# Cross-attention, rotary self-attention and capacity-limited expert layer over 1024 tokens

A Trainium2 kernel in raw Bass, and a series of changes to it. Each change is traced through the code, then its result is given.

The kernel first normalises `x` and projects the queries, then runs pipelined steps over 16 batches: the first two and the last ones are unrolled and a `Fori` covers the pairs between. In a step the PE projects one batch's context into keys and values while it scores the batch before; the scalar engine takes exponentials, the vector and Pool engines form low-order parts in `plow`, and the PE accumulates weighted values in `ps_out`, which the scalar engine copies to `osb2`. A second loop over 8 tiles of 128 tokens does the output projection, self-attention, gating and the expert products through the single PSUM tensor `ps_tile`. The engines are ordered only by hand-written semaphores with counted targets; `wait` turns a step number into a target, both for unrolled steps and for the loop.

## The inputs

The reference program's inputs, by name, type and shape:

~~~text
x: float32 [16, 64, 256]
ctx_1024: float32 [16, 1601, 256]
L0_xattn_Wq: float32 [256, 256]
L0_xattn_bq: float32 [256]
L0_xattn_Wk: float32 [256, 256]
L0_xattn_bk: float32 [256]
L0_xattn_Wv: float32 [256, 256]
L0_xattn_bv: float32 [256]
L0_xattn_Wo: float32 [256, 256]
L0_xattn_bo: float32 [256]
L0_attn_Wqkv: float32 [256, 768]
L0_attn_bqkv: float32 [768]
L0_attn_Wout: float32 [256, 256]
L0_attn_bout: float32 [256]
L0_ffn_wg: float32 [256, 8]
L0_ffn_W: float32 [8, 256, 256]
L0_ffn_b: float32 [8, 256]
~~~

## The kernel

This version passes the check below. Parts that the changes do not touch are left out, as marked.

~~~python
import numpy as np
import concourse.bass as bass
from concourse import mybir
from contextlib import ExitStack
P = 128
D = 256
KT = D // P
HEADS = 16
DH = D // HEADS
B = 16
SQ = 64
SK = 1601
NCH = -(-SK // P)
SKP = SK + SK % 2
LAST = SK - (NCH - 1) * P
HP = HEADS // 2
TILES = B * SQ // P
E = 8
CAP = B * SQ // E
EPS = 1e-5
VW = 66
OW = 65
NPAR = 4
NSB = 3
C_ID, C_TRI, C_MASK, C_J, C_DESC, C_ROPE = 0, 128, 256, 264, 266, 274
NCONST = C_ROPE + 2 * DH
NPIECE = -(-SK // 512)
KUNITS = KT * NPIECE
VUNITS = -(-NCH // 2)
MUNITS = HP * NPIECE
NF = KUNITS + VUNITS + MUNITS + 2
F_V, F_M, F_S = KUNITS, KUNITS + VUNITS, KUNITS + VUNITS + MUNITS
SLOTS = [list(range(2 * k, 2 * k + 2)) for k in range(4)]
_m = F_M
for _k in range(4, NCH):
    _take = 3 if _k < 8 else 4
    SLOTS.append(([F_V + _k - 4] if _k - 4 < VUNITS else []) + list(range(_m, _m + _take)))
    _m += _take
SLOTS[-1] += [F_S, F_S + 1]
GPS_CHUNKS = [7, 8, 9, 10, 11, 12]
DVE_CHUNKS = [k for k in range(NCH) if k not in GPS_CHUNKS]
def piece(n):
    return n * 512, min(512, SK - n * 512)
def keys_of(k):
    return k * P, (P if k < NCH - 1 else LAST)
ONES2 = float(np.array([0x3F803F80], np.uint32).view(np.float32)[0])
class Step:
    def __init__(self, i, u):
        self.i, self.u, self.par = i, u, u % 2
        self.front = i is not None or u < B
        self.attend = i is not None or 1 <= u <= B
        self.tail = i is not None or u >= 2
    def at(self, n, c):
        return n * self.u + c if self.i is None else self.i * (2 * n) + (n * self.u + c)
    def half(self, c):
        return self.u // 2 + c if self.i is None else self.i + (self.u // 2 + c)
def wait(eng, sem, step, n, c):
    if step.i is None and n * step.u + c <= 0:
        return
    assert n * step.u + c >= 0
    eng.wait_ge(sem, step.at(n, c))
def run_steps(eng, emit, upto, last):
    emit(Step(None, 0))
    emit(Step(None, 1))
    with eng.Fori(0, (upto - 2) // 2) as i:
        emit(Step(i, 2))
        emit(Step(i, 3))
    for u in range(upto, last):
        emit(Step(None, u))
def last_use(k, slots_now, slots_before):
    for j in range(k - 1, -1, -1):
        if slots_now[j] == slots_now[k]:
            return j
    n = len(slots_before)
    for j in range(n - 1, -1, -1):
        if slots_before[j] == slots_now[k]:
            return j - n
    raise ValueError(k)
POS = {f: n for n, f in enumerate(f for slot in SLOTS for f in slot)}
F_BANK = [n % 2 for n in range(NF)]
V_READ = POS[F_M - 1] + 1
S_BANK = [h % NSB for h in range(2 * NCH)]
P_SLOT = [[(k + par) % NPAR for k in range(NCH)] for par in range(2)]
F_PREV = [last_use(f, F_BANK, F_BANK) for f in range(NF)]
S_PREV = [last_use(h, S_BANK, S_BANK) for h in range(2 * NCH)]
P_PREV = [[last_use(k, P_SLOT[par], P_SLOT[1 - par]) for k in range(NCH)] for par in range(2)]
def build(nc, x, ctxT, wqT, wkT, wvT, bqk, woT, wqkv, wout, brows, wg, weT, be, consts, out):
    f32, bf16 = mybir.dt.float32, mybir.dt.bfloat16
    ALU, ACT, AX = mybir.AluOpType, mybir.ActivationFunctionType, mybir.AxisListType
    ctx = ExitStack()
    with ctx:
        def sb(name, shape, dt=f32):
            return ctx.enter_context(nc.sbuf_tensor(name, shape, dt))
        def sem(name):
            return ctx.enter_context(nc.semaphore(name))
# ... lines 96 to 100 left out
        ones_f = sb("ones_f", [P, P])
        half_neg = sb("half_neg", [P, TILES])
        x_all = sb("x_all", [P, TILES * D])
        att_all = sb("att_all", [P, TILES * D])
        cbuf = [sb(f"cbuf{p}", [P, KT, SK]) for p in range(2)]
        clow = [sb(f"clow{p}", [P, KT, SK], bf16) for p in range(2)]
# ... lines 107 to 136 left out
        q_dram = [nc.dram_tensor(f"q_parts{n}", [B, P, KT, P], bf16, kind="Internal").ap() for n in range(2)]
# ... lines 138 to 165 left out
        ps_front = ctx.enter_context(nc.psum_tensor("ps_front", [P, 2, 512], f32))
        ps_score = ctx.enter_context(nc.psum_tensor("ps_score", [P, NSB, 512], f32))
        ps_out = ctx.enter_context(nc.psum_tensor("ps_out", [P, 2, 512], f32))
        ps_tile = ctx.enter_context(nc.psum_tensor("ps_tile", [P, 512], f32))
        ld_x, ld_c, ld_w, ld_wq, ld_b, ld_t, ld_e = (
            sem(n) for n in ("ld_x", "ld_c", "ld_w", "ld_wq", "ld_b", "ld_t", "ld_e"))
        ones_set, chain0, ve0_rdy, rs0_rdy = (sem(n) for n in ("ones_set", "chain0", "ve0_rdy", "rs0_rdy"))
        fills_set = sem("fills_set")
        h0_rdy, h0T_ps, h0T_rdy, q_ps, q_rdy, qbd_rdy, q_sent, w_rdy = (
            sem(n) for n in ("h0_rdy", "h0T_ps", "h0T_rdy", "q_ps", "q_rdy", "qbd_rdy", "q_sent", "w_rdy"))
# ... lines 176 to 182 left out
        plow_dve, plow_gps = sem("plow_dve"), sem("plow_gps")
        out_copied, out_summed, att_done = sem("out_copied"), sem("out_summed"), sem("att_done")
        ev = {n: sem("t_" + n) for n in (
            "att_b", "attT_ps", "attT", "o_ps", "xb", "x1", "st1", "ag1", "ve1", "rs1",
            "h1", "h1T_ps", "h1T", "qk_ps", "qk", "v_ps", "v", "rotA", "rotB", "rot",
            "rT_ps", "rT", "kbd", "s_ps0", "s_ps1", "smax0", "smax1", "sub0", "sub1", "sexp",
            "ssum", "srec", "pT_ps0", "pT_ps1", "pT0", "pT1", "pv_ps", "att2", "att2T_ps", "att2T",
            "w_ps", "x1b", "x2", "st2", "ag2", "ve2", "rs2", "h2", "h2T_ps", "h2T",
            "lg_ps", "lg", "lmax", "lneg", "eqd", "eqm", "mask", "ex", "gate", "loc_ps",
            "keep", "cum", "wgt", "wT_ps", "wT", "b_ps", "y0", "y", "out",
            "e_ps0", "e_ps1", "e_ps2", "e_ps3")}
        y_step = sem("t_y_step")
        block = ctx.enter_context(nc.Block())
        def c_high(par, k, n0, n):
            return cbuf[par][:, k, :].bitcast(bf16)[:, 2 * n0 + 1:2 * (n0 + n):2]
        def p_high(slot, c0, n):
            return prob[slot][:, :].bitcast(bf16)[:, 2 * c0 + 1:2 * (c0 + n):2]
        @block.sync
        def _(sp):
            sp.dma_start(x_all[:, :].rearrange("p (t d) -> p t d", t=TILES),
                         x.rearrange("(t p) d -> p t d", p=P)).then_inc(ld_x, 16)
            sp.dma_start(wq_sb, wqT.rearrange("(k p) n -> p k n", p=P)).then_inc(ld_wq, 16)
            sp.dma_start(cbuf[0][:, :, :], ctxT[0].rearrange("(k p) n -> p k n", p=P)).then_inc(c_loaded[0], 16)
            def steps(step):
                par = step.par
                now, nxt = step.at(1, 0), step.at(1, 2)
                wait(sp, score_done, step, 2 * NCH, -2 * NCH)
                sp.wait_ge(q_sent, 32)
                for g, n in enumerate((0, 0, 1)):
                    src = q_dram[n][bass.ds(now, 1)] if step.i is not None else q_dram[n][step.u:step.u + 1]
                    for r in range(4):
                        sp.dma_start(qstack[par][32 * g:32 * g + 32, :, :]
                                     .rearrange("p (t r) c -> p r t c", r=4)[:, r],
                                     src[0, 32 * r:32 * r + 32]).then_inc(q_loaded, 16)
                for t in range(KT):
                    wait(sp, front_free, step, NF, NPIECE * (t + 1))
                    for g, src in enumerate((khigh, klow, khigh)):
                        for r in range(4):
                            sp.dma_start(kstack[par][32 * g:32 * g + 32, 4 * t + r, 0:SK],
                                         src[32 * r:32 * r + 32, t, :]).then_inc(k_stacked[t], 16)
                if step.i is not None or step.u + 2 < B:
                    wait(sp, front_done, step, NF, V_READ)
                    src = ctxT[nxt] if step.i is None else ctxT[bass.ds(nxt, 1)][0]
                    sp.dma_start(cbuf[par][:, :, :], src.rearrange("(k p) n -> p k n", p=P))\
                        .then_inc(c_loaded[par], 16)
            sp.wait_ge(q_ps, 4)
            sp.dma_start(cbuf[1][:, :, :], ctxT[1].rearrange("(k p) n -> p k n", p=P)).then_inc(c_loaded[1], 16)
            sp.wait_ge(qbd_rdy, 4)
            sp.dma_start(q_dram[0].rearrange("b p t c -> p b t c"), qbd_hi).then_inc(q_sent, 16)
            sp.dma_start(q_dram[1].rearrange("b p t c -> p b t c"), qbd_lo).then_inc(q_sent, 16)
            sp.wait_ge(q_sent, 32)
            run_steps(sp, steps, B - 2, B)
            sp.wait_ge(front_done, NF * (B - 1) + V_READ)
            for k in range(KT):
                sp.dma_start(we_sb[k].rearrange("p (e n) -> p e n", e=E),
                             weT.rearrange("e (k p) n -> k p e n", p=P)[k]).then_inc(ld_e, 16)
            with sp.Fori(0, TILES) as tile:
                row = sp.snap(tile * P)
                sp.wait_ge(ev["y"], tile + 1)
                sp.wait_ge(ld_x, 16)
                sp.dma_start(out[bass.ds(row, P), :], y[:, :]).then_inc(ev["out"], 16)
            sp.wait_ge(ev["out"], 16 * TILES)
        @block.gpsimd
        def _(pool):
            nc.gpsimd.memset(ones_f[:, :], 1.0).then_inc(ones_set, 1)
            nc.gpsimd.memset(half_neg[:, :], -0.5).then_inc(ones_set, 1)
            pool.dma_start(cst[:, :], consts).then_inc(ld_c, 16)
            pool.dma_start(w_f[0][:, :, :], wkT.rearrange("(k p) n -> p k n", p=P)).then_inc(ld_w, 16)
            pool.dma_start(w_f[1][:, :, :], wvT.rearrange("(k p) n -> p k n", p=P)).then_inc(ld_w, 16)
            pool.dma_start(bcol[:, :, :], bqk).then_inc(ld_b, 16)
            pool.dma_start(wo_sb[:, :, :], woT.rearrange("(k p) n -> p k n", p=P)).then_inc(ld_t, 16)
            pool.dma_start(wqkv_sb[:, :, :], wqkv.rearrange("(k p) n -> p k n", p=P)).then_inc(ld_t, 16)
            pool.dma_start(wout_sb[:, :, :], wout.rearrange("(k p) n -> p k n", p=P)).then_inc(ld_t, 16)
            pool.dma_start(wg_sb[:, :, :], wg.rearrange("(k p) n -> p k n", p=P)).then_inc(ld_t, 16)
            pool.dma_start(be_sb[:, :], be).then_inc(ld_t, 16)
            pool.dma_start(brow[:, :, :].rearrange("p a n -> p (a n)"), brows.partition_broadcast(P)).then_inc(ld_t, 16)
            pool.wait_ge(ones_set, 2)
            pool.wait_ge(ve0_rdy, 1)
            nc.gpsimd.tensor_tensor(rs0[:, :], ve0[:, :], half_neg[:, :], ALU.pow).then_inc(rs0_rdy, 1)
            def low_context(step, par):
                for k in range(KT):
                    for a, n in ((0, 801), (801, 800)):
                        nc.gpsimd.tensor_tensor(clow[par][:, k, a:a + n], cbuf[par][:, k, a:a + n],
                                                c_high(par, k, a, n), ALU.subtract).then_inc(clow_done, 1)
            pool.wait_ge(c_loaded[0], 16)
            low_context(None, 0)
            def steps(step):
                par = step.par
                if step.i is not None or step.u + 1 < B:
                    pool.wait_ge(c_loaded[1 - par], ctx_value(step))
                    wait(pool, front_done, step, NF, -NF + V_READ)
                    low_context(step, 1 - par)
                if step.attend:
                    b = 1 - par
                    for k in GPS_CHUNKS:
                        _, n = keys_of(k)
                        slot = P_SLOT[b][k]
                        wait(pool, exp_done, step, 2 * NCH, 2 * k + 2 - 2 * NCH)
                        wait(pool, pv_done, step, NCH, P_PREV[b][k] + 1 - NCH)
                        nc.gpsimd.tensor_tensor(plow[slot][0:n, :], prob[slot][0:n, :], p_high(slot, 0, HP * P)[0:n],
                                                ALU.subtract).then_inc(plow_gps, 1)
            def ctx_value(step):
                if step.i is None:
                    return 16 * ((step.u + 1) // 2 + 1)
                return step.i * 16 + 16 * ((step.u + 1) // 2 + 1)
            run_steps(pool, steps, B - 2, B + 2)
            with pool.Fori(0, TILES) as tile:
                for n in range(2):
                    pool.wait_ge(ev[("ve1", "ve2")[n]], tile + 1)
                    nc.gpsimd.tensor_tensor(rs[:, n:n + 1], ve[:, n:n + 1], half_neg[:, 0:1], ALU.pow)\
                        .then_inc(ev[("rs1", "rs2")[n]], 1)
        @block.tensor
        def _(pe):
            pe.wait_ge(ld_c, 16)
            for t in range(TILES):
                pe.wait_ge(h0_rdy, t + 1)
                if t >= 2:
# ... lines 300 to 304 left out
            pe.wait_ge(ld_wq, 16)
            pe.wait_ge(h0T_rdy, TILES)
            for o in range(KT):
                for half in range(2):
                    for k, hT in enumerate((h0T, h0T2)):
                        mm = nc.tensor.matmul(ps_score[:, half, :] if o == 0 else ps_out[:, half, :],
                                              wq_sb[:, k, o * P:(o + 1) * P], hT[:, half * 512:half * 512 + 512],
                                              start=(k == 0), stop=(k == KT - 1))
                    mm.then_inc(q_ps, 1)
            pe.wait_ge(w_rdy, 4)
            def front_unit(step, f):
# ... lines 316 to 318 left out
                if f < F_V:
# ... lines 320 to 322 left out
                    for j, (w, c, k) in enumerate(terms):
                        rhs = clow[par][:, k, n0:n0 + nn] if c else c_high(par, k, n0, nn)
                        mm = nc.tensor.matmul(bank[:, 0:nn], w[0][:, k, t * P:(t + 1) * P], rhs,
                                              start=(j == 0), stop=(j == len(terms) - 1))
                elif f < F_M:
                    for a, c in enumerate(range(2 * (f - F_V), min(2 * (f - F_V) + 2, NCH))):
                        n0, nn = keys_of(c)
                        terms = [(w, hi, k) for k in range(KT) for w, hi in ((w_hi, 1), (w_lo, 1), (w_hi, 0))]
                        for j, (w, hi, k) in enumerate(terms):
                            lhs = c_high(par, k, n0, nn) if hi else clow[par][:, k, n0:n0 + nn]
                            mm = nc.tensor.matmul(bank[0:nn, a * D:(a + 1) * D], lhs, w[1][:, k, :],
                                                  start=(j == 0), stop=(j == len(terms) - 1))
                elif f < F_S:
# ... lines 336 to 340 left out
                    mm = nc.tensor.matmul(bank[:, 0:nn], qstack[par][0:96, hp, :], kstack[par][0:96, hp, n0:n0 + nn],
                                          start=True, stop=True)
                else:
                    wait(pe, shift_ready, step, 1, 1)
                    for j in range(4):
# ... lines 346 to 349 left out
            def score_half(step, h):
                k, e = divmod(h, 2)
                n0, nn = keys_of(k)
                par = 1 - step.par
                wait(pe, exp_done, step, 2 * NCH, S_PREV[h] + 1 - 2 * NCH)
                for j in range(4):
                    hp = 4 * e + j
                    mm = nc.tensor.matmul(ps_score[0:nn, S_BANK[h], j * P:(j + 1) * P],
                                          kstack[par][0:98, hp, n0:n0 + nn], qstack[par][0:98, hp, :],
                                          start=True, stop=True)
                mm.then_inc(score_done, 1)
            def weigh(step, k, back):
# ... lines 362 to 364 left out
                if k in GPS_CHUNKS:
                    wait(pe, plow_gps, step, len(GPS_CHUNKS), GPS_CHUNKS.index(k) + 1 - back * len(GPS_CHUNKS))
                else:
                    wait(pe, plow_dve, step, len(DVE_CHUNKS), DVE_CHUNKS.index(k) + 1 - back * len(DVE_CHUNKS))
                if k == 0:
                    wait(pe, out_copied, step, 1, -back)
                for hp in range(HP):
                    o = ps_out[:, hp // 4, (hp % 4) * OW:(hp % 4 + 1) * OW]
                    for part in range(2):
                        lhs = plow[slot][0:nn, hp * P:(hp + 1) * P] if part else p_high(slot, hp * P, P)[0:nn]
                        mm = nc.tensor.matmul(o, lhs, vstack[b][0:nn, k, hp, 0:OW],
                                              start=(k == 0 and part == 0 and hp % 4 == 0),
                                              stop=(k == NCH - 1 and part == 1 and hp % 4 == 3),
                                              skip_group_check=True)
                mm.then_inc(pv_done, 1)
            def steps(step):
                for k in range(NCH):
                    if k >= 2 and step.attend:
                        weigh(step, k - 2, 1)
                    if k < 2 and step.tail:
                        weigh(step, NCH - 2 + k, 2)
                    if step.attend:
                        if k == 0:
                            if step.i is None and step.u == 1:
                                pe.wait_ge(fills_set, 7)
                            wait(pe, front_free, step, NF, 0)
                        score_half(step, 2 * k)
                        score_half(step, 2 * k + 1)
                    if step.front:
                        if k == 0:
                            pe.wait_ge(c_loaded[step.par], step.half(1) * 16)
                            wait(pe, clow_done, step, 4, 4)
                        for f in SLOTS[k]:
                            front_unit(step, f)
            run_steps(pe, steps, B, B + 2)
            def transposes(src, n, need, free, done, tile):
                pe.wait_ge(ev[need], tile + 1)
                if free is not None:
                    pe.wait_ge(ev[free[0]], tile + free[1])
                for j in range(n):
                    mm = nc.tensor.transpose(ps_tile[:, j * P:(j + 1) * P], src[:, j * P:(j + 1) * P], ident)
                mm.then_inc(ev[done], 1)
            def product(lhsT, rhs, n, need, free, done, tile):
                pe.wait_ge(ev[need], tile + 1)
                if free is not None:
                    pe.wait_ge(ev[free], tile + 1)
                for k in range(KT):
                    mm = nc.tensor.matmul(ps_tile[:, 0:n], lhsT[:, k, :], rhs(k), start=(k == 0), stop=(k == KT - 1))
                mm.then_inc(ev[done], 1)
            pe.wait_ge(ld_t, 16 * 6)
            pe.wait_ge(ld_e, 16 * KT)
            pe.wait_ge(ones_set, 2)
            with pe.Fori(0, TILES) as tile:
                transposes(att_b, 2, "att_b", ("y", 0), "attT_ps", tile)
                product(attT, lambda k: wo_sb[:, k, :], D, "attT", None, "o_ps", tile)
                transposes(h1, 2, "h1", None, "h1T_ps", tile)
                product(h1T, lambda k: wqkv_sb[:, k, 0:2 * D], 2 * D, "h1T", None, "qk_ps", tile)
                product(h1T, lambda k: wqkv_sb[:, k, 2 * D:3 * D], D, "qk", None, "v_ps", tile)
                transposes(rot, 4, "rot", ("v", 1), "rT_ps", tile)
                for g in range(2):
                    pe.wait_ge(ev["kbd"], tile + 1)
                    if g == 1:
                        pe.wait_ge(ev["sub0"], tile + 1)
                    for b in range(2):
                        mm = nc.tensor.matmul(ps_tile[64 * b:64 * b + 64, :], qkT[:, g, 64 * b:64 * b + 64], kbd[:, g, b, :],
                                              start=True, stop=True)
                    mm.then_inc(ev[f"s_ps{g}"], 1)
                for g in range(2):
                    transposes(sc[:, g, :], 4, "sexp", ("sub1", 1) if g == 0 else ("pT0", 1), f"pT_ps{g}", tile)
                pe.wait_ge(ev["pT1"], tile + 1)
                for hp in range(HP):
                    for b in range(2):
                        mm = nc.tensor.matmul(ps_tile[64 * b:64 * b + 64, hp * 32:(hp + 1) * 32],
                                              pT[:, hp, 64 * b:64 * b + 64],
                                              vbd[b][:, hp, :, :].rearrange("p j d -> p (j d)"), start=True, stop=True)
                mm.then_inc(ev["pv_ps"], 1)
                transposes(att2, 2, "att2", None, "att2T_ps", tile)
                product(att2T, lambda k: wout_sb[:, k, :], D, "att2T", None, "w_ps", tile)
                transposes(h2, 2, "h2", None, "h2T_ps", tile)
                product(h2T, lambda k: wg_sb[:, k, :], E, "h2T", None, "lg_ps", tile)
                pe.wait_ge(ev["mask"], tile + 1)
                pe.wait_ge(ev["cum"], tile)
                nc.tensor.matmul(ps_tile[:, 0:E], tri, mask[:, :], start=True, stop=False)
                nc.tensor.matmul(ps_tile[:, 0:E], ones_f[:, :], cum[:, :], start=False, stop=True).then_inc(ev["loc_ps"], 1)
                pe.wait_ge(ev["wgt"], tile + 1)
                nc.tensor.transpose(ps_tile[0:E, 0:P], wgt[:, :], ident).then_inc(ev["wT_ps"], 1)
                pe.wait_ge(ev["wT"], tile + 1)
                nc.tensor.matmul(ps_tile[:, 0:D], wT[:, :], be_sb[:, :], start=True, stop=True).then_inc(ev["b_ps"], 1)
                for n in range(E // 2):
                    if n == 0:
                        pe.wait_ge(ev["y0"], tile + 1)
                    else:
                        pe.wait_ge(y_step, tile * E + 2 * n)
                    for k in range(KT):
# ... lines 459 to 461 left out
        @block.scalar
        def _(act):
            for t in range(TILES):
                act.wait_ge(h0T_ps, t + 1)
                for k, hT in enumerate((h0T, h0T2)):
                    cp = nc.scalar.copy(hT[:, t * P:(t + 1) * P], ps_front[:, t % 2, k * P:(k + 1) * P])
                cp.then_inc(h0T_rdy, 1)
            def steps(step):
                par = step.par
                for k in range(NCH):
                    if k == 2 and step.tail:
                        wait(act, pv_done, step, NCH, -NCH)
                        wait(act, att_done, step, 2, -4)
                        nc.scalar.copy(osb2[:, :, :], ps_out[:, :, 0:4 * OW]).then_inc(out_copied, 1)
                    if step.attend:
                        b = 1 - par
                        _, nn = keys_of(k)
                        slot = P_SLOT[b][k]
                        for e in range(2):
                            h = 2 * k + e
                            wait(act, score_done, step, 2 * NCH, h + 1 - 2 * NCH)
                            if e == 0:
                                wait(act, pv_done, step, NCH, P_PREV[b][k] + 1 - NCH)
                            nc.scalar.activation(prob[slot][0:nn, e * 512:e * 512 + 512],
                                                 ps_score[0:nn, S_BANK[h], :], ACT.Exp).then_inc(exp_done, 1)
                    if step.front:
                        for f in SLOTS[k]:
                            if f >= F_M and f < F_S:
                                continue
                            wait(act, front_done, step, NF, POS[f] + 1)
                            bank = ps_front[:, F_BANK[POS[f]], :]
                            if f < F_V:
                                t, n = divmod(f, NPIECE)
                                n0, nn = piece(n)
                                if n == 0:
                                    wait(act, k_stacked[t], step, 192, 0)
                                nc.scalar.activation(khigh[:, t, n0:n0 + nn], bank[:, 0:nn], ACT.Identity,
                                                     bias=bcol[:, 1, t:t + 1]).then_inc(high_done, 1)
                            elif f < F_M:
                                c0 = 2 * (f - F_V)
                                nch = min(2, NCH - c0)
                                rows = P if c0 + nch < NCH else LAST
                                if f == F_V:
                                    wait(act, pv_done, step, NCH, -NCH)
                                nc.scalar.copy(vstack[par][0:rows, c0:c0 + nch, :, 0:32],
                                               bank[0:rows, 0:nch * D].rearrange("p (c h d) -> p c h d", c=nch, h=HP))\
                                    .then_inc(high_done, 1)
                            else:
                                h0_ = 4 * (f - F_S)
                                nc.scalar.copy(qstack[par][96:98, h0_:h0_ + 4, :],
                                               bank[96:98, :].rearrange("p (h c) -> p h c", h=4)).then_inc(front_free, 1)
            run_steps(act, steps, B, B + 2)
            def evacuate(dst, n, need, done, tile):
                act.wait_ge(ev[need], tile + 1)
                nc.scalar.copy(dst, ps_tile[:, 0:n]).then_inc(ev[done], 1)
            flat = lambda a: a[:, :, :].rearrange("p a b -> p (a b)")
            with act.Fori(0, TILES) as tile:
                evacuate(flat(attT), D, "attT_ps", "attT", tile)
                evacuate(flat(h1T), D, "h1T_ps", "h1T", tile)
                evacuate(flat(qkT), 2 * D, "rT_ps", "rT", tile)
                for g in range(2):
                    act.wait_ge(ev[f"sub{g}"], tile + 1)
                    nc.scalar.activation(sc[:, g, :], sc[:, g, :], ACT.Exp).then_inc(ev["sexp"], 1) if g == 1 else \
                        nc.scalar.activation(sc[:, g, :], sc[:, g, :], ACT.Exp)
                for g in range(2):
                    evacuate(flat(pT)[:, g * 512:(g + 1) * 512], 512, f"pT_ps{g}", f"pT{g}", tile)
                evacuate(flat(att2T), D, "att2T_ps", "att2T", tile)
                evacuate(flat(h2T), D, "h2T_ps", "h2T", tile)
                act.wait_ge(ev["lneg"], tile + 1)
                nc.scalar.activation(ex[:, :], lg[:, :], ACT.Exp, bias=one1[:, 1:2], accum_out=one1[:, 2:3])\
                    .then_inc(ev["ex"], 1)
                act.wait_ge(ev["wT_ps"], tile + 1)
                nc.scalar.copy(wT[:, :], ps_tile[0:E, 0:P]).then_inc(ev["wT"], 1)
        @block.vector
        def _(dve):
            count = [0]
            def link(ins):
                count[0] += 1
                ins.then_inc(chain0, 1)
                dve.wait_ge(chain0, count[0])
            nc.vector.memset(kstack[0][96:98, :, :].rearrange("p a n -> p (a n)").bitcast(f32), ONES2).then_inc(fills_set, 1)
            for p in range(2):
                nc.vector.memset(vstack[p][:, :, :, 64:66], 1.0).then_inc(fills_set, 1)
            dve.wait_ge(ld_x, 16)
            for t in range(TILES):
                st = nc.vector.bn_stats(st0[:, t, :], x_all[:, t * D:(t + 1) * D])
            link(st)
            for t in range(TILES):
                ag = nc.vector.bn_aggr(mv0[:, t, :], st0[:, t, :])
            link(ag)
# ... lines 552 to 556 left out
            dve.wait_ge(rs0_rdy, 1)
            for t in range(TILES):
                if t >= 4:
                    dve.wait_ge(h0T_ps, t - 3)
# ... lines 561 to 569 left out
            for o in range(KT):
                for half in range(2):
                    dve.wait_ge(q_ps, 2 * o + half + 1)
                    last = nc.vector.tensor_scalar(
                        qT[o][:, half * 512:half * 512 + 512], ps_score[:, half, :] if o == 0 else ps_out[:, half, :],
                        DH ** -0.5, bq4[:, o:o + 1], ALU.mult, ALU.add)
            link(last)
# ... lines 577 to 579 left out
            for o in range(KT):
                last = nc.vector.tensor_tensor(qlo[o][:, :], qT[o][:, :], qhi[o][:, :], ALU.subtract)
            link(last)
            for o in range(KT):
                for src, dst in ((qhi[o], qbd_hi), (qlo[o], qbd_lo)):
                    for j in range(2):
                        last = nc.vector.tensor_scalar(dst[:, :, o, j * SQ:(j + 1) * SQ],
                                                       src[:, :].rearrange("p (b q) -> p b q", b=B), jmask[:, j:j + 1], None,
                                                       ALU.mult)
                    last.then_inc(qbd_rdy, 1)
            dve.wait_ge(q_sent, 32)
            nc.vector.memset(kstack[1][96:98, :, :].rearrange("p a n -> p (a n)").bitcast(f32), ONES2).then_inc(fills_set, 1)
            nc.vector.memset(cum[:, :], 0.0).then_inc(fills_set, 1)
            for b in range(2):
                nc.vector.memset(vbd[b][:, :, :, :], 0.0).then_inc(fills_set, 1)
            def low_prob(step, k):
                b = 1 - step.par
                _, nn = keys_of(k)
                slot = P_SLOT[b][k]
                wait(dve, exp_done, step, 2 * NCH, 2 * k + 2 - 2 * NCH)
                wait(dve, pv_done, step, NCH, P_PREV[b][k] + 1 - NCH)
                nc.vector.tensor_tensor(plow[slot][0:nn, :], prob[slot][0:nn, :], p_high(slot, 0, HP * P)[0:nn],
                                        ALU.subtract).then_inc(plow_dve, 1)
            def steps(step):
                par = step.par
                for k in range(NCH):
                    if step.attend and k >= 1 and k - 1 in DVE_CHUNKS:
                        low_prob(step, k - 1)
                    if k == 3 and step.tail:
# ... lines 609 to 615 left out
                        for j in range(2):
                            half = slice(64 * j, 64 * j + 64)
                            dst = att_all[rows, bass.ds(col, D)] if step.i is not None else att_all[rows, col:col + D]
                            nc.vector.tensor_tensor(
                                dst.rearrange("p (h j d) -> p h j d", h=HP, j=2)[:, :, j, :],
                                osum[half, :, j * DH:(j + 1) * DH],
                                orec[half, :].unsqueeze(2).to_broadcast([64, HP, DH]), ALU.mult).then_inc(att_done, 1)
                    if step.front:
                        for f in SLOTS[k]:
# ... lines 625 to 637 left out
                            elif f < F_M:
                                c0 = 2 * (f - F_V)
                                nch = min(2, NCH - c0)
                                rows = P if c0 + nch < NCH else LAST
                                v = vstack[par][0:rows, c0:c0 + nch, :, :]
                                nc.vector.tensor_tensor(v[:, :, :, 32:64],
# ... lines 644 to 659 left out
            def tt(out_, a, b, op, done, tile, need=(), back=False):
                for n in need:
                    dve.wait_ge(ev[n], tile + 1)
                nc.vector.tensor_tensor(out_, a, b, op).then_inc(ev[done], 1)
            def normalise(n, src, dst, src_ev, tile, between):
                a = n + 1
                dve.wait_ge(ev[src_ev], tile + 1)
                nc.vector.bn_stats(stats[:, n, :], src[:, :]).then_inc(ev[f"st{a}"], 1)
                dve.wait_ge(ev[f"st{a}"], tile + 1)
                between()
                nc.vector.bn_aggr(mv[:, n, :], stats[:, n, :]).then_inc(ev[f"ag{a}"], 1)
                dve.wait_ge(ev[f"ag{a}"], tile + 1)
                nc.vector.tensor_scalar_add(ve[:, n:n + 1], mv[:, n, 1:2], EPS).then_inc(ev[f"ve{a}"], 1)
                dve.wait_ge(ev[f"rs{a}"], tile + 1)
                nc.vector.tensor_scalar(dst[:, :], src[:, :], mv[:, n, 0:1], rs[:, n:n + 1], ALU.subtract, ALU.mult)\
                    .then_inc(ev[f"h{a}"], 1)
            dve.wait_ge(ld_t, 16 * 6)
            dve.wait_ge(att_done, 2 * B)
            with dve.Fori(0, TILES) as tile:
                col = tile * D
                tt(att_b[:, :], att_all[:, bass.ds(col, D)], brow[:, 0, :], ALU.add, "att_b", tile)
                tt(xb[:, :], x_all[:, bass.ds(col, D)], brow[:, 1, :], ALU.add, "xb", tile)
                tt(x1[:, :], ps_tile[:, 0:D], xb[:, :], ALU.add, "x1", tile, ("o_ps", "xb"))
# ... lines 683 to 737 left out
                dve.wait_ge(ev["eqm"], tile + 1)
                nc.vector.tensor_scalar(mask[:, :], desc, one1[:, 3:4], None, ALU.is_equal).then_inc(ev["mask"], 1)
                dve.wait_ge(ev["ex"], tile + 1)
                nc.vector.reciprocal(one1[:, 4:5], one1[:, 2:3]).then_inc(ev["gate"], 1)
                dve.wait_ge(ev["loc_ps"], tile + 1)
                dve.wait_ge(ev["mask"], tile + 1)
                nc.vector.scalar_tensor_tensor(keep[:, :], ps_tile[:, 0:E], float(CAP), mask[:, :], ALU.is_lt, ALU.mult)\
                    .then_inc(ev["keep"], 1)
                tt(cum[:, :], cum[:, :], mask[:, :], ALU.add, "cum", tile)
                dve.wait_ge(ev["keep"], tile + 1)
                dve.wait_ge(ev["gate"], tile + 1)
                nc.vector.tensor_scalar(wgt[:, :], keep[:, :], one1[:, 4:5], None, ALU.mult).then_inc(ev["wgt"], 1)
                dve.wait_ge(ev["out"], tile * 16)
                tt(y[:, :], ps_tile[:, 0:D], x2[:, :], ALU.add, "y0", tile, ("b_ps",))
                dve.wait_ge(ev["y0"], tile + 1)
                for n in range(E):
                    if n % 2 == 0:
                        dve.wait_ge(ev[f"e_ps{n // 2}"], tile + 1)
                    if n:
                        dve.wait_ge(y_step, tile * E + n)
                    last = nc.vector.scalar_tensor_tensor(y[:, :], ps_tile[:, (n % 2) * D:(n % 2 + 1) * D], wgt[:, n:n + 1],
                                                          y[:, :], ALU.mult, ALU.add).then_inc(y_step, 1)
                dve.wait_ge(y_step, tile * E + E)
                nc.vector.tensor_copy(one1[:, 5:6], y[:, 0:1]).then_inc(ev["y"], 1)
_INS = ["x", "ctxT", "wqT", "wkT", "wvT", "bqk", "woT", "wqkv", "wout", "brows", "wg", "weT", "be", "consts"]
# ... lines 763 to 776 left out
def kernel(**inputs):
# ... lines 778 to 783 left out
    arrays = {
# ... lines 785 to 789 left out
        "wqkv": a["L0_attn_Wqkv"], "wout": a["L0_attn_Wout"],
        "wg": a["L0_ffn_wg"], "weT": t(a["L0_ffn_W"], 0, 2, 1), "be": a["L0_ffn_b"], "consts": shape_constants(),
        "bqk": t(_np.stack([a["L0_xattn_bq"], a["L0_xattn_bk"]]).reshape(2, KT, P), 2, 0, 1),
        "brows": _np.concatenate([a["L0_xattn_bv"], a["L0_xattn_bo"], a["L0_attn_bqkv"], a["L0_attn_bout"]]),
# ... lines 794 to 796 left out
    for name in _INS:
        v = _np.ascontiguousarray(arrays[name])
        ins[f"in_{name}"] = v
        args.append(nc.dram_tensor(f"in_{name}", v.shape, _mybir.dt.from_np(v.dtype), kind="ExternalInput").ap())
    args.append(nc.dram_tensor("out_0", (B * SQ, D), _mybir.dt.float32, kind="ExternalOutput").ap())
# ... lines 802 to 805 left out
~~~

## The check

Each version is built for the chip and then run in the instruction-level simulator with its race detector on. The run must end, and the outputs must be finite and agree with the reference within bounds. A version can fail by a data race (a PSUM bank conflict among them), a semaphore race, a deadlock, NaN or inf, wrong values, a read of memory that it has not written, or a refusal by the build. The simulator fills memory that was never written with NaN and refuses most reads of bytes that still belong to an earlier tile.

## Change 1, to the kernel above

~~~diff
--- before.py
+++ after.py
@@ -386,7 +386,7 @@
                     if step.attend:
                         if k == 0:
                             if step.i is None and step.u == 1:
-                                pe.wait_ge(fills_set, 7)
+                                pe.wait_ge(fills_set, 6)
                             wait(pe, front_free, step, NF, 0)
                         score_half(step, 2 * k)
                         score_half(step, 2 * k + 1)
~~~

The change lowers the PE's one wait on `fills_set`, made before its first `score_half`, from 7 to 6, while the vector engine still increments it seven times. Two things are to be checked: whether a count of 6 covers every fill of `kstack` and `vstack` that the attention steps read, and whether the last `vbd` memset is ordered before the PE's reads of `vbd` by other waits.

The memsets counted on `fills_set` stand in the vector engine's stream in this order: `kstack[0]`, `vstack[0]`, `vstack[1]`, `kstack[1]`, `cum`, `vbd[0]`, `vbd[1]`. Each adds 1. The Trainium skill (PSUM — Partial Sum Buffer) gives VectorE a strict FIFO queue, so a count of 6 leaves only the memset of `vbd[1]` open. `score_half` reads rows 96:98 of `kstack`, which are fills 1 and 4. `weigh` reads `vstack[b][0:nn, k, hp, 0:OW]`, whose column 64 comes from fills 2 and 3. All four lie under the count, and so does `cum`, fill 5.

The PE's matmuls on `vbd` stand in the tile loop, behind the wait on `ev["att_b"]` for `tile + 1` in the loop's first `transposes`. The vector engine makes that add after `dve.wait_ge(att_done, 2 * B)`, and the 32 multiplies counted there all follow the `vbd` memsets in its stream. The seventh fill is therefore complete before any tile work starts, and an engine is ordered behind its increment.

Verdict: it passes the check.

Result: the version passed the check.

## Change 2, to the kernel above

~~~diff
--- before.py
+++ after.py
@@ -471,7 +471,6 @@
                 for k in range(NCH):
                     if k == 2 and step.tail:
                         wait(act, pv_done, step, NCH, -NCH)
-                        wait(act, att_done, step, 2, -4)
                         nc.scalar.copy(osb2[:, :, :], ps_out[:, :, 0:4 * OW]).then_inc(out_copied, 1)
                     if step.attend:
                         b = 1 - par
~~~

The change removes the scalar engine's wait on `att_done` before it copies `ps_out` into `osb2`. Two things are to be checked: whether the wait on `pv_done` orders the previous batch's reads of `osb2` before the copy, through `plow_dve` and the vector engine's program order, and whether that order also holds in the unrolled steps before and after the `Fori`.

The removed line asked at step u for 2u − 4 on `att_done`. The vector engine raises that by 2 in each `if k == 3 and step.tail:` block, so the target stood for the block of step u − 1. `wait(act, pv_done, step, NCH, -NCH)` asks for 13(u − 1), reached when the PE has weighed chunk 12 at k = 1 of step u. Earlier in its stream, at k = 8 of step u − 1, the PE weighed chunk 6 behind `plow_dve` at 7(u − 1). `low_prob(step, k - 1)` supplies that count at k = 7, after the k = 3 block in the vector engine's strict FIFO. The block is over before `pv_done` reaches its target, so the removed order is still implied.

The `Fori` covers steps 2 to 15, and `at` gives the same targets there. Steps 0 and 1 have no tail, and step 2 has no earlier copy. Steps 16 and 17 look back to 15 and 16, which both attend; step 17 asks for 208, which its own two tail weighs complete.

Verdict: it passes the check.

Result: the version passed the check.

## Change 3, on top of change 1

~~~diff
--- before.py
+++ after.py
@@ -57,7 +57,7 @@
 def wait(eng, sem, step, n, c):
     if step.i is None and n * step.u + c <= 0:
         return
-    assert n * step.u + c >= 0
+    assert n * step.u + c > 0
     eng.wait_ge(sem, step.at(n, c))
 def run_steps(eng, emit, upto, last):
     emit(Step(None, 0))
@@ -235,13 +235,13 @@
             sp.wait_ge(front_done, NF * (B - 1) + V_READ)
             for k in range(KT):
                 sp.dma_start(we_sb[k].rearrange("p (e n) -> p e n", e=E),
-                             weT.rearrange("e (k p) n -> k p e n", p=P)[k]).then_inc(ld_e, 16)
+                             weT.rearrange("e (k p) n -> k p e n", p=P)[k]).then_inc(ev["out"] if k else ld_e, 16)
             with sp.Fori(0, TILES) as tile:
                 row = sp.snap(tile * P)
                 sp.wait_ge(ev["y"], tile + 1)
                 sp.wait_ge(ld_x, 16)
                 sp.dma_start(out[bass.ds(row, P), :], y[:, :]).then_inc(ev["out"], 16)
-            sp.wait_ge(ev["out"], 16 * TILES)
+            sp.wait_ge(ev["out"], 16 * TILES + 16)
         @block.gpsimd
         def _(pool):
             nc.gpsimd.memset(ones_f[:, :], 1.0).then_inc(ones_set, 1)
@@ -412,10 +412,11 @@
                     mm = nc.tensor.matmul(ps_tile[:, 0:n], lhsT[:, k, :], rhs(k), start=(k == 0), stop=(k == KT - 1))
                 mm.then_inc(ev[done], 1)
             pe.wait_ge(ld_t, 16 * 6)
-            pe.wait_ge(ld_e, 16 * KT)
+            pe.wait_ge(ld_e, 16)
+            pe.wait_ge(ev["out"], 16)
             pe.wait_ge(ones_set, 2)
             with pe.Fori(0, TILES) as tile:
-                transposes(att_b, 2, "att_b", ("y", 0), "attT_ps", tile)
+                transposes(att_b, 2, "att_b", None, "attT_ps", tile)
                 product(attT, lambda k: wo_sb[:, k, :], D, "attT", None, "o_ps", tile)
                 transposes(h1, 2, "h1", None, "h1T_ps", tile)
                 product(h1T, lambda k: wqkv_sb[:, k, 0:2 * D], 2 * D, "h1T", None, "qk_ps", tile)
@@ -443,7 +444,7 @@
                 transposes(h2, 2, "h2", None, "h2T_ps", tile)
                 product(h2T, lambda k: wg_sb[:, k, :], E, "h2T", None, "lg_ps", tile)
                 pe.wait_ge(ev["mask"], tile + 1)
-                pe.wait_ge(ev["cum"], tile)
+                pe.wait_ge(ev["cum"], tile + 1)
                 nc.tensor.matmul(ps_tile[:, 0:E], tri, mask[:, :], start=True, stop=False)
                 nc.tensor.matmul(ps_tile[:, 0:E], ones_f[:, :], cum[:, :], start=False, stop=True).then_inc(ev["loc_ps"], 1)
                 pe.wait_ge(ev["wgt"], tile + 1)
@@ -471,7 +472,6 @@
                 for k in range(NCH):
                     if k == 2 and step.tail:
                         wait(act, pv_done, step, NCH, -NCH)
-                        wait(act, att_done, step, 2, -4)
                         nc.scalar.copy(osb2[:, :, :], ps_out[:, :, 0:4 * OW]).then_inc(out_copied, 1)
                     if step.attend:
                         b = 1 - par
@@ -589,7 +589,7 @@
                     last.then_inc(qbd_rdy, 1)
             dve.wait_ge(q_sent, 32)
             nc.vector.memset(kstack[1][96:98, :, :].rearrange("p a n -> p (a n)").bitcast(f32), ONES2).then_inc(fills_set, 1)
-            nc.vector.memset(cum[:, :], 0.0).then_inc(fills_set, 1)
+            nc.vector.memset(cum[:, :], 0.0).then_inc(ev["cum"], 1)
             for b in range(2):
                 nc.vector.memset(vbd[b][:, :, :, :], 0.0).then_inc(fills_set, 1)
             def low_prob(step, k):
@@ -747,7 +747,7 @@
                 dve.wait_ge(ev["keep"], tile + 1)
                 dve.wait_ge(ev["gate"], tile + 1)
                 nc.vector.tensor_scalar(wgt[:, :], keep[:, :], one1[:, 4:5], None, ALU.mult).then_inc(ev["wgt"], 1)
-                dve.wait_ge(ev["out"], tile * 16)
+                dve.wait_ge(ev["out"], tile * 16 + 16)
                 tt(y[:, :], ps_tile[:, 0:D], x2[:, :], ALU.add, "y0", tile, ("b_ps",))
                 dve.wait_ge(ev["y0"], tile + 1)
                 for n in range(E):
~~~

The change tightens the assert in `wait`, counts the second `we_sb` load on `ev["out"]` and the `cum` memset on `ev["cum"]` with shifted targets, and drops the `att_done` and `y` waits. Two things are to be checked: whether each wait on `ev["out"]` can be met only by the transfers it stands for, and whether `pv_done` orders reads of `osb2` before its next overwrite.

The load with `k` = 1 adds 16 to `ev["out"]` and each of the 8 stores adds 16, which makes 144. The PE waits for 16 before its tile loop; a store needs `ev["y"]`, which follows that loop's products, so only the load can supply them. `ld_e` counts the other load alone. In tile t the vector engine waits for `tile * 16 + 16` while store t still needs a later `ev["y"]`. The target equals everything issued so far, and SP ends on 144.

At step u the copy waits for 13(u − 1) on `pv_done`. The PE weighed chunk 6 in step u − 1 behind `plow_dve` at 7(u − 1), raised by a `low_prob` that follows the vector engine's `k == 3` block in strict FIFO order. That block is over before `osb2` is overwritten. In the `Fori` the dropped `att_done` wait gave 2·2 − 4 = 0 at u = 2, the only printed target that the tighter assert would refuse.

For the dropped `y` wait, `att_b` of tile t follows `dve.wait_ge(y_step, tile * E + E)` of tile t − 1, which closes the reads of `ps_tile`. The memset plus t adds give `ev["cum"]` its `tile + 1`, and `fills_set` still receives six.

Verdict: it passes the check.

Result: the version passed the check.

## Change 4, to the kernel above

~~~diff
--- before.py
+++ after.py
@@ -412,10 +412,11 @@
                     mm = nc.tensor.matmul(ps_tile[:, 0:n], lhsT[:, k, :], rhs(k), start=(k == 0), stop=(k == KT - 1))
                 mm.then_inc(ev[done], 1)
             pe.wait_ge(ld_t, 16 * 6)
-            pe.wait_ge(ld_e, 16 * KT)
+            pe.wait_ge(ld_e, 16)
+            pe.wait_ge(ev["out"], 16)
             pe.wait_ge(ones_set, 2)
             with pe.Fori(0, TILES) as tile:
-                transposes(att_b, 2, "att_b", ("y", 0), "attT_ps", tile)
+                transposes(att_b, 2, "att_b", None, "attT_ps", tile)
                 product(attT, lambda k: wo_sb[:, k, :], D, "attT", None, "o_ps", tile)
                 transposes(h1, 2, "h1", None, "h1T_ps", tile)
                 product(h1T, lambda k: wqkv_sb[:, k, 0:2 * D], 2 * D, "h1T", None, "qk_ps", tile)
~~~

The change makes the PE wait for 16 on `ld_e` and 16 on `ev["out"]` before its tile loop, and drops the `y` wait from the `att_b` transposes. Two things are to be checked: whether the PE's two waits together cover both loads into `we_sb`, and whether `ev["out"]` can reach 16 without work that follows the PE's wait on it.

Both loads into `we_sb` carry `.then_inc(ld_e, 16)`, so `ld_e` totals 32, and SP issues them back to back. The Trainium skill (DMA: Bandwidth & Descriptors) says that increments arrive engine by engine and that two transfers in flight on one semaphore can fill a count together. A count of 16 therefore proves neither load, and `ev["out"]` counts no load here. That is a fault, and the reads of `we_sb` that it leaves uncovered stand in the tile loop, which the PE does not enter.

`ev["out"]` is raised only by SP's `sp.dma_start(out[bass.ds(row, P), :], y[:, :])`. The store of tile 0 waits for `ev["y"]` at 1, which the vector engine's last copy of that tile raises. The vector engine gets through `att_b` and `xb`, and then its `x1` add needs `ev["o_ps"]` at 1. The PE raises that with `product(attT, ...)` inside the loop, behind `pe.wait_ge(ev["out"], 16)`. The count stays at 0: the PE waits for SP, SP for the vector engine, and the vector engine for the PE.

Verdict: it deadlocks.

Result: the version deadlocked.

~~~text
DeadlockException: Deadlock detected!
simulate(): machine quiescent with 19 timeline(s) still parked — deadlock:
  core 0 I-3388: parked on SemWait { wait: SyncWait { sync_type: semaphore, id: 207, ant_name: Some("t_out"), wait_mode: sem_ge_imm, wait_value: Some(16), wait_reg: None }, receive_overhead_ns: 12 }
  core 0 I-395: parked on SemWait { wait: SyncWait { sync_type: semaphore, id: 206, ant_name: Some("t_y"), wait_mode: sem_ge_reg, wait_value: None, wait_reg: Some("SP_tmp_392") }, receive_overhead_ns: 0 }
  core 0 I-4188: parked on SemWait { wait: SyncWait { sync_type: semaphore, id: 140, ant_name: Some("t_attT_ps"), wait_mode: sem_ge_reg, wait_value: None, wait_reg: Some("Activation_tmp_4185") }, receive_overhead_ns: 8 }
[cut]
~~~

## Change 5, on top of change 3

~~~diff
--- before.py
+++ after.py
@@ -444,7 +444,7 @@
                 transposes(h2, 2, "h2", None, "h2T_ps", tile)
                 product(h2T, lambda k: wg_sb[:, k, :], E, "h2T", None, "lg_ps", tile)
                 pe.wait_ge(ev["mask"], tile + 1)
-                pe.wait_ge(ev["cum"], tile + 1)
+                pe.wait_ge(ev["cum"], tile)
                 nc.tensor.matmul(ps_tile[:, 0:E], tri, mask[:, :], start=True, stop=False)
                 nc.tensor.matmul(ps_tile[:, 0:E], ones_f[:, :], cum[:, :], start=False, stop=True).then_inc(ev["loc_ps"], 1)
                 pe.wait_ge(ev["wgt"], tile + 1)
~~~

The change lowers the PE's wait on `ev["cum"]` from `tile + 1` to `tile`, with the memset of `cum` still counted on that semaphore. Two things are to be checked: whether `fills_set` or another wait orders that memset before the first tile's matmul on `cum`, and whether `ev["mask"]` orders the previous tile's add into `cum` before the PE reads it.

`ev["cum"]` receives 1 from the memset and 1 from each tile's add, so the wait at tile 0 asks for 0 and orders nothing. In the version it starts from, `fills_set` counts six fills: two of `kstack`, two of `vstack` and two of `vbd`. The `cum` memset stands just before both `vbd` memsets in the vector engine's strict FIFO. `pe.wait_ge(fills_set, 6)` needs both of those, and it stands at step 1, ahead of the whole tile loop. The first matmul on `cum` reads zeros that are complete.

At tile t above 0 the target t covers the memset and t − 1 adds, which leaves out the add of tile t − 1. The PE also waits for `ev["mask"]` at `tile + 1`. The vector engine writes `mask` of tile t after that add, eight `y` updates and `dve.wait_ge(y_step, tile * E + E)`, so the add is complete when the PE passes. The add of tile t itself follows `dve.wait_ge(ev["loc_ps"], tile + 1)`, raised by the matmul that reads `cum`, so the PE never sees it early.

Verdict: it passes the check.

Result: the version passed the check.
